# Earlier copy and folding of the first contraction block in the tensor and scalar engine schedules

A Trainium2 kernel in raw Bass, reviewed for correctness before it was run.

## The reference

~~~python
import numpy as np
import jax
import jax.numpy as jnp
def _softmax(x, axis=-1):
    return jax.nn.softmax(x, axis=axis)
def _gelu(x):
    return jax.nn.gelu(x, approximate=True)
def _silu(x):
    return jax.nn.silu(x)
def _sigmoid(x):
    return jax.nn.sigmoid(x)
def _layernorm(x, axis=-1, eps=1e-05):
    m = jnp.mean(x, axis=axis, keepdims=True)
    v = jnp.var(x, axis=axis, keepdims=True)
    return (x - m) / jnp.sqrt(v + eps)
def _scatter_add(tgt, idx, src, axis=0):
    return tgt.at[idx].add(src)
def _segment_sum(src, seg, n):
    return jax.ops.segment_sum(src, seg, n)
kernel_name = 'mk_dlrm_tower_d1_rec_r8_a25f33'
def setup_inputs(seed: int=0):
    np.random.seed(seed)
    _w = jnp.asarray
    def _rec_inputs():
        import jax
        import jax.numpy as jnp
        _tk = jax.random.key(seed)
        dense_ctx = jax.random.normal(jax.random.fold_in(_tk, 190), (512, 16), jnp.float32)
        ids = jnp.stack([jax.random.randint(jax.random.fold_in(_tk, 200 + f), (512,), 0, v, jnp.int32) for f, v in enumerate([125000, 125000, 125000, 1250, 1000, 12500, 12500, 12500, 1250, 1250, 1000, 1250, 1250, 1000, 1250, 1250, 1000, 1250, 1250, 1000, 1250, 1250, 1250, 1250, 1250, 12500, 1250, 12500, 12500, 1250, 12500, 1250])], axis=1)
        tbl_0 = 0.05 * jax.random.normal(jax.random.fold_in(_tk, 500 + 0), (125000, 64), jnp.float32)
        tbl_1 = 0.05 * jax.random.normal(jax.random.fold_in(_tk, 500 + 1), (125000, 64), jnp.float32)
        tbl_2 = 0.05 * jax.random.normal(jax.random.fold_in(_tk, 500 + 2), (125000, 64), jnp.float32)
        tbl_3 = 0.05 * jax.random.normal(jax.random.fold_in(_tk, 500 + 3), (1250, 64), jnp.float32)
        tbl_4 = 0.05 * jax.random.normal(jax.random.fold_in(_tk, 500 + 4), (1000, 64), jnp.float32)
        tbl_5 = 0.05 * jax.random.normal(jax.random.fold_in(_tk, 500 + 5), (12500, 64), jnp.float32)
        tbl_6 = 0.05 * jax.random.normal(jax.random.fold_in(_tk, 500 + 6), (12500, 64), jnp.float32)
        tbl_7 = 0.05 * jax.random.normal(jax.random.fold_in(_tk, 500 + 7), (12500, 64), jnp.float32)
        tbl_8 = 0.05 * jax.random.normal(jax.random.fold_in(_tk, 500 + 8), (1250, 64), jnp.float32)
        tbl_9 = 0.05 * jax.random.normal(jax.random.fold_in(_tk, 500 + 9), (1250, 64), jnp.float32)
        tbl_10 = 0.05 * jax.random.normal(jax.random.fold_in(_tk, 500 + 10), (1000, 64), jnp.float32)
        tbl_11 = 0.05 * jax.random.normal(jax.random.fold_in(_tk, 500 + 11), (1250, 64), jnp.float32)
        tbl_12 = 0.05 * jax.random.normal(jax.random.fold_in(_tk, 500 + 12), (1250, 64), jnp.float32)
        tbl_13 = 0.05 * jax.random.normal(jax.random.fold_in(_tk, 500 + 13), (1000, 64), jnp.float32)
        tbl_14 = 0.05 * jax.random.normal(jax.random.fold_in(_tk, 500 + 14), (1250, 64), jnp.float32)
        tbl_15 = 0.05 * jax.random.normal(jax.random.fold_in(_tk, 500 + 15), (1250, 64), jnp.float32)
        tbl_16 = 0.05 * jax.random.normal(jax.random.fold_in(_tk, 500 + 16), (1000, 64), jnp.float32)
        tbl_17 = 0.05 * jax.random.normal(jax.random.fold_in(_tk, 500 + 17), (1250, 64), jnp.float32)
        tbl_18 = 0.05 * jax.random.normal(jax.random.fold_in(_tk, 500 + 18), (1250, 64), jnp.float32)
        tbl_19 = 0.05 * jax.random.normal(jax.random.fold_in(_tk, 500 + 19), (1000, 64), jnp.float32)
        tbl_20 = 0.05 * jax.random.normal(jax.random.fold_in(_tk, 500 + 20), (1250, 64), jnp.float32)
        tbl_21 = 0.05 * jax.random.normal(jax.random.fold_in(_tk, 500 + 21), (1250, 64), jnp.float32)
        tbl_22 = 0.05 * jax.random.normal(jax.random.fold_in(_tk, 500 + 22), (1250, 64), jnp.float32)
        tbl_23 = 0.05 * jax.random.normal(jax.random.fold_in(_tk, 500 + 23), (1250, 64), jnp.float32)
        tbl_24 = 0.05 * jax.random.normal(jax.random.fold_in(_tk, 500 + 24), (1250, 64), jnp.float32)
        tbl_25 = 0.05 * jax.random.normal(jax.random.fold_in(_tk, 500 + 25), (12500, 64), jnp.float32)
        tbl_26 = 0.05 * jax.random.normal(jax.random.fold_in(_tk, 500 + 26), (1250, 64), jnp.float32)
        tbl_27 = 0.05 * jax.random.normal(jax.random.fold_in(_tk, 500 + 27), (12500, 64), jnp.float32)
        tbl_28 = 0.05 * jax.random.normal(jax.random.fold_in(_tk, 500 + 28), (12500, 64), jnp.float32)
        tbl_29 = 0.05 * jax.random.normal(jax.random.fold_in(_tk, 500 + 29), (1250, 64), jnp.float32)
        tbl_30 = 0.05 * jax.random.normal(jax.random.fold_in(_tk, 500 + 30), (12500, 64), jnp.float32)
        tbl_31 = 0.05 * jax.random.normal(jax.random.fold_in(_tk, 500 + 31), (1250, 64), jnp.float32)
        _rk = jax.random.fold_in(_tk, 7)
        W_top1 = 0.0606339 * jax.random.normal(jax.random.fold_in(_tk, 801), (272, 512), jnp.float32)
        W_top2 = 0.0441942 * jax.random.normal(jax.random.fold_in(_tk, 802), (512, 256), jnp.float32)
        W_top3 = 0.0625 * jax.random.normal(jax.random.fold_in(_tk, 803), (256, 1), jnp.float32)
        b_top1 = jnp.zeros((512,), jnp.float32)
        b_top2 = jnp.zeros((256,), jnp.float32)
        return (dense_ctx, ids, tbl_0, tbl_1, tbl_2, tbl_3, tbl_4, tbl_5, tbl_6, tbl_7, tbl_8, tbl_9, tbl_10, tbl_11, tbl_12, tbl_13, tbl_14, tbl_15, tbl_16, tbl_17, tbl_18, tbl_19, tbl_20, tbl_21, tbl_22, tbl_23, tbl_24, tbl_25, tbl_26, tbl_27, tbl_28, tbl_29, tbl_30, tbl_31, W_top1, b_top1, W_top2, b_top2, W_top3)
    dense_ctx, ids, tbl_0, tbl_1, tbl_2, tbl_3, tbl_4, tbl_5, tbl_6, tbl_7, tbl_8, tbl_9, tbl_10, tbl_11, tbl_12, tbl_13, tbl_14, tbl_15, tbl_16, tbl_17, tbl_18, tbl_19, tbl_20, tbl_21, tbl_22, tbl_23, tbl_24, tbl_25, tbl_26, tbl_27, tbl_28, tbl_29, tbl_30, tbl_31, W_top1, b_top1, W_top2, b_top2, W_top3 = _rec_inputs()
    def _L0_rec_setup():
        import jax, jax.numpy as jnp
        import numpy as np
        NUM_COLS = 32
        EMBED_DIM = 64
        LAYER_DIMS = [128, 128]
        BATCH = 1024
        def _cin_layer(X, prev_x, W, b):
            bsz, m, d = X.shape
            h = prev_x.shape[1]
            x_i = jnp.einsum('bmd,bhd->bmhd', X, prev_x).reshape(bsz, m * h, d)
            x_i = jnp.einsum('oc,bcd->bod', W, x_i) + b[None, :, None]
            return x_i
        key = jax.random.key(seed)
        k_x, k_w0, k_w1 = jax.random.split(key, 3)
        X = jax.random.normal(k_x, (BATCH, NUM_COLS, EMBED_DIM), dtype=jnp.float32)
        in0 = NUM_COLS * NUM_COLS
        in1 = NUM_COLS * LAYER_DIMS[0]
        W0 = jax.random.normal(k_w0, (LAYER_DIMS[0], in0), dtype=jnp.float32) * (1.0 / np.sqrt(in0))
        b0 = jnp.zeros((LAYER_DIMS[0],), dtype=jnp.float32)
        W1 = jax.random.normal(k_w1, (LAYER_DIMS[1], in1), dtype=jnp.float32) * (1.0 / np.sqrt(in1))
        b1 = jnp.zeros((LAYER_DIMS[1],), dtype=jnp.float32)
        return {'X': X, 'W0': W0, 'b0': b0, 'W1': W1, 'b1': b1}
    _L0_rec_all = _L0_rec_setup()
    _L0_rec_in = {k: v for k, v in _L0_rec_all.items() if k in ('W0', 'b0', 'W1', 'b1')}
    del _L0_rec_all
    return {'dense_ctx': dense_ctx, 'ids': ids, 'tbl_0': tbl_0, 'tbl_1': tbl_1, 'tbl_2': tbl_2, 'tbl_3': tbl_3, 'tbl_4': tbl_4, 'tbl_5': tbl_5, 'tbl_6': tbl_6, 'tbl_7': tbl_7, 'tbl_8': tbl_8, 'tbl_9': tbl_9, 'tbl_10': tbl_10, 'tbl_11': tbl_11, 'tbl_12': tbl_12, 'tbl_13': tbl_13, 'tbl_14': tbl_14, 'tbl_15': tbl_15, 'tbl_16': tbl_16, 'tbl_17': tbl_17, 'tbl_18': tbl_18, 'tbl_19': tbl_19, 'tbl_20': tbl_20, 'tbl_21': tbl_21, 'tbl_22': tbl_22, 'tbl_23': tbl_23, 'tbl_24': tbl_24, 'tbl_25': tbl_25, 'tbl_26': tbl_26, 'tbl_27': tbl_27, 'tbl_28': tbl_28, 'tbl_29': tbl_29, 'tbl_30': tbl_30, 'tbl_31': tbl_31, 'W_top1': W_top1, 'b_top1': b_top1, 'W_top2': W_top2, 'b_top2': b_top2, 'W_top3': W_top3, 'L0_rec_W0': _L0_rec_in['W0'], 'L0_rec_b0': _L0_rec_in['b0'], 'L0_rec_W1': _L0_rec_in['W1'], 'L0_rec_b1': _L0_rec_in['b1']}
def reference(dense_ctx, ids, tbl_0, tbl_1, tbl_2, tbl_3, tbl_4, tbl_5, tbl_6, tbl_7, tbl_8, tbl_9, tbl_10, tbl_11, tbl_12, tbl_13, tbl_14, tbl_15, tbl_16, tbl_17, tbl_18, tbl_19, tbl_20, tbl_21, tbl_22, tbl_23, tbl_24, tbl_25, tbl_26, tbl_27, tbl_28, tbl_29, tbl_30, tbl_31, W_top1, b_top1, W_top2, b_top2, W_top3, L0_rec_W0, L0_rec_b0, L0_rec_W1, L0_rec_b1):
    import jax
    import jax.numpy as jnp
    def _L0_rec_ref(X, W0, b0, W1, b1):
        import jax, jax.numpy as jnp
        import numpy as np
        NUM_COLS = 32
        EMBED_DIM = 64
        LAYER_DIMS = [128, 128]
        BATCH = 1024
        def _cin_layer(X, prev_x, W, b):
            bsz, m, d = X.shape
            h = prev_x.shape[1]
            x_i = jnp.einsum('bmd,bhd->bmhd', X, prev_x).reshape(bsz, m * h, d)
            x_i = jnp.einsum('oc,bcd->bod', W, x_i) + b[None, :, None]
            return x_i
        prev_x = X
        cin_outs = []
        for W, b in ((W0, b0), (W1, b1)):
            x_i = _cin_layer(X, prev_x, W, b)
            cin_outs.append(x_i.sum(axis=2))
            prev_x = x_i
        return jnp.concatenate(cin_outs, axis=1)
    e = jnp.stack([tbl_0[ids[:, 0]], tbl_1[ids[:, 1]], tbl_2[ids[:, 2]], tbl_3[ids[:, 3]], tbl_4[ids[:, 4]], tbl_5[ids[:, 5]], tbl_6[ids[:, 6]], tbl_7[ids[:, 7]], tbl_8[ids[:, 8]], tbl_9[ids[:, 9]], tbl_10[ids[:, 10]], tbl_11[ids[:, 11]], tbl_12[ids[:, 12]], tbl_13[ids[:, 13]], tbl_14[ids[:, 14]], tbl_15[ids[:, 15]], tbl_16[ids[:, 16]], tbl_17[ids[:, 17]], tbl_18[ids[:, 18]], tbl_19[ids[:, 19]], tbl_20[ids[:, 20]], tbl_21[ids[:, 21]], tbl_22[ids[:, 22]], tbl_23[ids[:, 23]], tbl_24[ids[:, 24]], tbl_25[ids[:, 25]], tbl_26[ids[:, 26]], tbl_27[ids[:, 27]], tbl_28[ids[:, 28]], tbl_29[ids[:, 29]], tbl_30[ids[:, 30]], tbl_31[ids[:, 31]]], axis=1)
    z = _L0_rec_ref(e, L0_rec_W0, L0_rec_b0, L0_rec_W1, L0_rec_b1)
    z = z.reshape(z.shape[0], -1)
    h = jnp.concatenate([z, dense_ctx], axis=1)
    h = jnp.maximum(h @ W_top1 + b_top1, 0.0)
    h = jnp.maximum(h @ W_top2 + b_top2, 0.0)
    y = h @ W_top3
    return y
_drawn_inputs = setup_inputs
def setup_inputs(seed=0):
    import zlib
    import numpy as np
    out = dict(_drawn_inputs(seed))
    spreads = {'b_top1': (0.0, 1.364),
     'b_top2': (0.0, 0.551),
     'L0_rec_b0': (0.0, 0.1),
     'L0_rec_b1': (0.0, 0.1)}
    factors = {'tbl_0': 8.0,
     'tbl_1': 8.0,
     'tbl_2': 8.0,
     'tbl_3': 8.0,
     'tbl_4': 8.0,
     'tbl_5': 8.0,
     'tbl_6': 8.0,
     'tbl_7': 8.0,
     'tbl_8': 8.0,
     'tbl_9': 8.0,
     'tbl_10': 8.0,
     'tbl_11': 8.0,
     'tbl_12': 8.0,
     'tbl_13': 8.0,
     'tbl_14': 8.0,
     'tbl_15': 8.0,
     'tbl_16': 8.0,
     'tbl_17': 8.0,
     'tbl_18': 8.0,
     'tbl_19': 8.0,
     'tbl_20': 8.0,
     'tbl_21': 8.0,
     'tbl_22': 8.0,
     'tbl_23': 8.0,
     'tbl_24': 8.0,
     'tbl_25': 8.0,
     'tbl_26': 8.0,
     'tbl_27': 8.0,
     'tbl_28': 8.0,
     'tbl_29': 8.0,
     'tbl_30': 8.0,
     'tbl_31': 8.0,
     'L0_rec_W0': 8.0,
     'L0_rec_W1': 5.645,
     'dense_ctx': 3.35}
    for name, (base, spread) in spreads.items():
        noise = np.random.default_rng([zlib.crc32(name.encode()), seed]).standard_normal(out[name].shape)
        drawn = base * np.exp(spread * noise) if base else spread * noise
        out[name] = jnp.asarray(drawn.astype(out[name].dtype))
    for name, factor in factors.items():
        out[name] = (out[name] * factor).astype(out[name].dtype)
    return out
~~~

## The kernel before

This version passed the check below.

~~~python
import concourse.bass as bass
from concourse import mybir
from contextlib import ExitStack
import numpy as np
B = 512
M = 32
D = 64
O = 128
HALF = M // 2
SHIFTS = 4
LAST = 4
QUART = HALF // 2
GRAM = QUART
OUTER, INNER, SQUARE, NEXT = 0, 16, 24, 32
NEAR = QUART * (QUART + 1) // 2
FAR = HALF
PAIRS = NEAR + 2 * FAR
COLS = PAIRS + GRAM + 1
VCOLS = NEAR + 1 + FAR
WIDE_Z = HALF + QUART
NEAR_X, FAR_X = QUART * WIDE_Z, QUART * HALF
UNIT = 32
SUB = UNIT // 2
GROUP = 8
UNITS = 4
CHUNK = UNIT * UNITS
CHUNKS = B // CHUNK
ALL = CHUNKS * UNITS
PER_GATHER = 128 // M
TILES = UNIT // PER_GATHER
NARROW = 1
BLOCKS = [(u, 2) for u in range(0, ALL - 2, 2)] + [(ALL - 2, 1), (ALL - 1, 1)]
TOP1, TOP2 = 512, 256
DENSE = 16
BANK = 512
W1_PARTS = (0, 2, 8, 16, 24, 32)
def build(nc, table, ids, base, w1t, w0p, w0x, w0g, cin_b, top1, top1d, top2, top3, b_top, dense, out):
    F32, I32 = mybir.dt.float32, mybir.dt.int32
    ALU, ACT = mybir.AluOpType, mybir.ActivationFunctionType
    with ExitStack() as ctx:
        def sb(name, cols, dt=F32):
            return ctx.enter_context(nc.sbuf_tensor(name, [128, cols], dt))
        def sem(name):
            return ctx.enter_context(nc.semaphore(name))
        def at(t, col, dims, part=0, parts=128):
            row = t[:, :].ap[0][0]
            return bass.AP(t[:, :].tensor, part * row + col, [[row, parts]] + dims)
        t_sb = sb("t_sb", 2 * COLS * CHUNK)
        coef = sb("coef", M * (NEAR_X + FAR_X))
        coef_t_at = COLS * CHUNK
        rows = sb("rows", UNITS * TILES * D)
        prod = [sb(f"prod{n}", SUB // 2 * 4 * COLS) for n in range(4)]
        xx = [sb(f"xx{n}", SUB * M) for n in range(2)]
        w1_sb = sb("w1_sb", M * O)
        w0g_sb = sb("w0g_sb", GRAM * O)
        ident = sb("ident", 128)
        stack = [sb(f"stack{n}", UNIT * n) for n in (1, 2)]
        acc_sb = [sb(f"acc_sb{n}", 2 * O) for n in range(2)]
        hid1 = [sb(f"hid1_{n}", TOP1) for n in range(2)]
        hid2 = [sb(f"hid2_{n}", TOP2) for n in range(2)]
        y_sb = sb("y_sb", B)
        cin_bias = sb("cin_bias", 4)
        top_bias = sb("top_bias", 6)
        top3_sb = sb("top3_sb", 2)
        idx = sb("idx", ALL * TILES, I32)
        cross = coef
        far_at = M * NEAR_X
        near_in, far_in = 0, 2 * 4 * (NEAR + 1)
        cross_in = far_in + 2 * 2 * 4 * FAR
        base_in = cross_in + 2 * 4 * QUART * WIDE_Z
        ids_in = base_in + idx.shape[1]
        w0p_at = coef_t_at + 128 * VCOLS
        w0x_at = w0p_at + 2 * 4 * VCOLS
        top1_at, top1d_at = 0, 2 * TOP1
        top2_at = top1d_at + TOP1
        dense_at = top2_at + 4 * TOP2
        z_at = dense_at + B
        psum = ctx.enter_context(nc.psum_tensor("psum", [128, 8 * BANK], F32))
        def bank(n, col=0, cols=BANK, part=0, parts=128):
            return psum[part:part + parts, n * BANK + col:n * BANK + col + cols]
        XT = (0, 6)
        ACC = 1
        TG = 2
        TOP = 7
        Z_BANK = [TOP] * 6 + [XT[0]] * 3
        C_BANKS = (TOP, ACC, TG, TG + 1)
        W_BANKS = (TG, TG + 1, TG + 2, TG + 3, ACC, TOP)
        ids_in_sb = sem("ids_in_sb")
        w0p_in_sb, w0x_in_sb = sem("w0p_in_sb"), sem("w0x_in_sb")
        w1_in_sb = [sem(f"w1_in_sb{n}") for n in range(len(W1_PARTS) - 1)]
        small_in_sb = sem("small_in_sb")
        top_in_sb = sem("top_in_sb")
        w0g_in_sb = sem("w0g_in_sb")
        idx_ready = sem("idx_ready")
        ident_zero, ident_ready = sem("ident_zero"), sem("ident_ready")
        gathered = [[sem(f"gathered{s}_{g}") for g in range(2)] for s in range(UNITS)]
        xt_done = sem("xt_done")
        xx_ready = sem("xx_ready")
        gram_ready = sem("gram_ready")
        prod_ready = sem("prod_ready")
        fills_ready = sem("fills_ready")
        w0_ready = sem("w0_ready")
        bias_ready = sem("bias_ready")
        t_done = sem("t_done")
        t_copied = [sem(f"t_copied{p}") for p in range(2)]
        packed = [sem(f"packed{b}") for b in range(len(BLOCKS))]
        block_done = sem("block_done")
        acc_copied = sem("acc_copied")
        z_done, z_copied = sem("z_done"), sem("z_copied")
        stack_ready = sem("stack_ready")
        u_done = sem("u_done")
        u_copied = sem("u_copied")
        fold_step = sem("fold_step")
        coef_tr = sem("coef_tr")
        coef_ready = [sem(f"coef_ready{n}") for n in range(2)]
        l1_done, l1_ready = sem("l1_done"), sem("l1_ready")
        l2_done, l2_ready = sem("l2_done"), sem("l2_ready")
        l3_done, l3_ready = sem("l3_done"), sem("l3_ready")
        stored = sem("stored")
        SLOTS = [(n, 2) for n in range(0, M, 2)]
        STEPS_W = (("near", 0), ("near", 1), ("far", 0), ("far", 1), ("near", 2), ("near", 3))
        for kind, n in STEPS_W:
            SLOTS += [(QUART * n + x, 2) for x in range(0, QUART, 2)] if kind == "near" else [(HALF * n + x, 4) for x in range(0, HALF, 4)]
        FIRST = M // 2
        V_GROUPS = -(-VCOLS // 4)
        COPIER = [int(n >= 5 and n % 3 == 2) for n in range(V_GROUPS)]
        FOLD_ALL = 12
        TOP_DMAS = 6
        def wait(eng, s, n):
            if n > 0:
                eng.wait_ge(s, n)
        block = ctx.enter_context(nc.Block())
        def t_at(u):
            return u // UNITS % 2 * COLS * CHUNK + u % UNITS * UNIT
        def copier(group, p):
            return int(p == 1 and (group % 2 == 1 if 8 <= group < 4 * (ALL - 1) else group < 8 or group % 4 > 1))
        def copied(n, groups):
            return sum(copier(i, p) == n if i // 4 >= NARROW else p == n == 0 for i in range(groups) for p in range(2))
        def transpose_rows(pe, u, g):
            pe.wait_ge(gathered[u % UNITS][g], 16 * TILES // 2 * (u // UNITS + 1))
            for ready in (xx_ready, prod_ready):
                wait(pe, ready, 2 * (u - 1) + g + 1)
            for t in range(TILES // 4):
                c = (u % UNITS * TILES + TILES // 2 * g + 2 * t) * D
                last = pe.matmul(bank(XT[g], 128 * t, 128), rows[:, c:c + 2 * D], ident[:, :],
                                 is_transpose=True, start=True, stop=True)
            last.then_inc(xt_done, 1)
        def narrow_group(pe, u, v):
            g = v // 2
            p, x0 = prod[2 * (u % 2) + g], g * SUB // 2 * M
            for n in range(GROUP // 2):
                j = GROUP // 2 * (v % 2) + n
                x = x0 + j * M
                for k in range(2):
                    for e in range(2):
                        y = (4 * j + 2 * k + e) * COLS
                        for r in range(2):
                            last = pe.matmul(bank(TG + 2 * (v % 2) + r, n * COLS, COLS, 32 * (2 * e + k), M),
                                             xx[u % 2][D * r:D * (r + 1), x:x + M],
                                             p[D * r:D * (r + 1), y:y + COLS], start=True, stop=True)
            return last
        def wide_group(pe, u, v):
            g = v // 2
            p, x0 = prod[2 * (u % 2) + g], g * SUB // 2 * M
            for n in range(2):
                for i in range(2):
                    j = 4 * (v % 2) + 2 * i + n
                    x, y = x0 + j * M, 4 * j * COLS
                    for k in range(2):
                        for r in range(2):
                            last = pe.matmul(bank(TG + 2 * (v % 2) + r, 2 * n * COLS, 2 * COLS, 32 * (2 * i + k), M),
                                             xx[u % 2][D * r:D * (r + 1), x:x + M],
                                             p[D * r:D * (r + 1), y + 2 * k * COLS:y + 2 * (k + 1) * COLS],
                                             start=True, stop=True)
            return last
        def t_group(pe, u, v):
            if v % 2 == 0:
                pe.wait_ge(gram_ready, 2 * u + v // 2 + 1)
                pe.wait_ge(prod_ready, 2 * u + v // 2 + 1)
            for n in range(2):
                wait(pe, t_copied[n], copied(n, 4 * u + v - 1))
            last = (narrow_group if u < NARROW else wide_group)(pe, u, v)
            last.then_inc(t_done, 1)
        def t_half(pe, u, g):
            t_group(pe, u, 2 * g)
            t_group(pe, u, 2 * g + 1)
        def copy_t(eng, copy, n, u, v):
            if u == UNITS and v < 2:
                eng.wait_ge(coef_tr, V_GROUPS)
            if u >= 2 * UNITS:
                eng.wait_ge(block_done, (u - 2 * UNITS) // 2 + 1)
            eng.wait_ge(t_done, 4 * u + v + 1)
            if u < NARROW:
                src = at(psum, (TG + 2 * (v % 2)) * BANK, [[1, COLS], [BANK, 2], [COLS, GROUP // 2]])
                dst = at(t_sb, t_at(u) + v * GROUP // 2, [[CHUNK, COLS], [SUB, 2], [1, GROUP // 2]])
                copy(dst, src).then_inc(t_copied[n], 1)
            for p in range(2 if u >= NARROW else 0):
                if copier(4 * u + v, p) != n:
                    continue
                for e in range(2):
                    src = at(psum, (TG + 2 * (v % 2)) * BANK + e * COLS, [[1, COLS], [BANK, 2], [2 * COLS, 2]], D * p, D)
                    dst = at(t_sb, t_at(u) + v * GROUP + 4 * p, [[CHUNK, COLS], [2, 2], [1, 2]], D * e, D)
                    last = copy(dst, src)
                last.then_inc(t_copied[n], 1)
        def act_copy_t(act, u, v):
            copy_t(act, lambda o, i: act.activation(o, i, ACT.Copy), 0, u, v)
        def dve_copy_t(dve, u, v):
            copy_t(dve, dve.tensor_copy, 1, u, v)
        def act_xx(act, u, g):
            act.wait_ge(xt_done, 2 * u + g + 1)
            wait(act, t_done, 4 * (u - 2) + 2 * (g + 1))
            x0 = g * SUB // 2 * M
            act.activation(xx[u % 2][:, x0:x0 + SUB // 2 * M], bank(XT[g], 0, SUB // 2 * M), ACT.Copy).then_inc(xx_ready, 1)
        def act_gram(act, u, g):
            act.wait_ge(xx_ready, 2 * u + g + 1)
            wait(act, t_done, 4 * (u - 2) + 2 * (g + 1))
            src = at(xx[u % 2], g * SUB // 2 * M, [[GRAM, 2 * SUB], [1, GRAM]])
            dst = at(prod[2 * (u % 2) + g], PAIRS, [[COLS, 2 * SUB], [1, GRAM]])
            act.activation(dst, src, ACT.Copy).then_inc(gram_ready, 1)
        def products(dve, u, g):
            p, x, x0 = prod[2 * (u % 2) + g], xx[u % 2], g * SUB // 2 * M
            dve.wait_ge(xt_done, 2 * u + g + 1)
            dve.wait_ge(xx_ready, 2 * u + g + 1)
            wait(dve, t_done, 4 * (u - 2) + 2 * (g + 1))
            def pairs(col, out, first, a, second, b):
                return dve.tensor_tensor(at(p, col, out), at(psum, XT[g] * BANK + a, first), at(x, x0 + b, second), ALU.mult)
            pairs(OUTER, [[COLS, 2 * SUB], [4, 4], [1, 4]], [[QUART, 2 * SUB], [1, 4], [0, 4]], 0,
                  [[QUART, 2 * SUB], [0, 4], [1, 4]], 4)
            pairs(INNER, [[COLS, 2 * SUB], [4, 2], [2, 2], [1, 2]], [[QUART, 2 * SUB], [4, 2], [1, 2], [0, 2]], 0,
                  [[QUART, 2 * SUB], [4, 2], [0, 2], [1, 2]], 2)
            pairs(SQUARE, [[COLS, 2 * SUB], [1, QUART]], [[QUART, 2 * SUB], [1, QUART]], 0,
                  [[QUART, 2 * SUB], [1, QUART]], 0)
            pairs(NEXT, [[COLS, 2 * SUB], [1, 4]], [[QUART, 2 * SUB], [2, 4]], 0, [[QUART, 2 * SUB], [2, 4]], 1)
            pairs(NEAR, [[COLS, 2 * SUB], [1, 2 * FAR]], [[HALF, SUB], [1, QUART], [0, QUART]], 0,
                  [[HALF, SUB], [0, QUART], [1, QUART]], QUART).then_inc(prod_ready, 1)
        Z_HALF, Z_QUART = (QUART, 0, 0, 0), (0, HALF, HALF, HALF)
        def w_bank(n):
            return W_BANKS[n % len(W_BANKS)]
        def w_bank_free(pe, n):
            wait(pe, u_copied, n - len(W_BANKS) + 1)
        def pair_products(pe, n):
            x0, count = SLOTS[n]
            w_bank_free(pe, n)
            if n == 0:
                pe.wait_ge(w0_ready, 1)
            for x in range(x0, x0 + count):
                if x in W1_PARTS:
                    pe.wait_ge(w1_in_sb[W1_PARTS.index(x)], 16)
                last = pe.matmul(bank(w_bank(n), (x - x0) * 4 * VCOLS, 4 * VCOLS), w1_sb[:, x * O:(x + 1) * O],
                                 at(t_sb, w0p_at + x // HALF * 4 * VCOLS, [[1, 4 * VCOLS]]), start=True, stop=True)
            last.then_inc(u_done, 1)
        def near_products(pe, n):
            x0, count = SLOTS[n]
            w_bank_free(pe, n)
            if n == FIRST:
                pe.wait_ge(w0_ready, 2)
            for x in range(x0, x0 + count):
                last = pe.matmul(bank(w_bank(n), (x - x0) * NEAR_X, NEAR_X), w1_sb[:, x * O:(x + 1) * O],
                                 at(t_sb, w0x_at + x // QUART * NEAR_X, [[1, NEAR_X]]), start=True, stop=True)
            last.then_inc(u_done, 1)
        def far_products(pe, n):
            x0, count = SLOTS[n]
            w_bank_free(pe, n)
            q = x0 // QUART ^ 1
            for x in range(x0, x0 + count):
                last = pe.matmul(bank(w_bank(n), (x - x0) * FAR_X, FAR_X), w1_sb[:, x * O:(x + 1) * O],
                                 at(t_sb, w0x_at + q * NEAR_X + Z_HALF[q], [[WIDE_Z, QUART], [1, HALF]]), start=True, stop=True)
            last.then_inc(u_done, 1)
        def copy_pairs(act, n):
            act.wait_ge(u_done, n + 1)
            src = at(psum, w_bank(n) * BANK, [[4 * VCOLS, 2], [VCOLS, 4], [1, VCOLS]])
            dst = at(t_sb, coef_t_at + SLOTS[n][0], [[1, 2], [M, 4], [128, VCOLS]])
            act.activation(dst, src, ACT.Copy).then_inc(u_copied, 1)
        def copy_cross(act, n):
            x0, count = SLOTS[n]
            c, size = (x0 * NEAR_X, 2 * NEAR_X) if count == 2 else (far_at + x0 * FAR_X, 4 * FAR_X)
            act.wait_ge(u_done, n + 1)
            act.activation(cross[:, c:c + size], bank(w_bank(n), 0, size), ACT.Copy).then_inc(u_copied, 1)
        def add_cross(dve, col, block, field, dims, src, src_dims):
            dst = coef_t_at + col * 128 + M * block + field
            return dve.tensor_tensor(at(t_sb, dst, dims), at(t_sb, dst, dims), at(cross, src, src_dims), ALU.add)
        def near_parts(q):
            k, e = divmod(q, 2)
            if q in (0, 3):
                return [(0, QUART if q == 0 else 0, WIDE_Z)]
            return [(Z_HALF[q], HALF * (1 - k), HALF), (Z_QUART[q], HALF * k + QUART * (1 - e), QUART)]
        def fold_near(dve, q, second):
            YS, XS, block, x = WIDE_Z, NEAR_X, 2 * (q % 2) + q // 2, q * QUART
            for z, f, n in near_parts(q):
                def add(col, dims, x_n, y_n, strides):
                    return add_cross(dve, col, block, f, [[128 * d, c] for d, c in dims] + [[1, n]],
                                     (x + x_n) * XS + y_n * YS + z, [[d, c] for d, (_, c) in zip(strides, dims)] + [[1, n]])
                add(OUTER, [(4, 4), (1, 4)], *((4, 0, (YS, XS)) if second else (0, 4, (XS, YS))))
                for m in (0, 4):
                    add(INNER + m, [(2, 2), (1, 2)], *((m + 2, m, (YS, XS)) if second else (m, m + 2, (XS, YS))))
                last = add(NEXT, [(1, 4)], *((1, 0) if second else (0, 1)), (2 * XS + 2 * YS,))
                if not second:
                    last = add(SQUARE, [(1, QUART)], 0, 0, (XS + YS,))
            last.then_inc(fold_step, 1)
        def fold_far(dve, k, second):
            def add(col, blocks, dims, x, a, src_dims):
                block = [[M * (blocks[1] - blocks[0]), len(blocks)]]
                return add_cross(dve, NEAR + 1 + col, blocks[0], HALF * (1 - k), block + dims + [[1, HALF]],
                                 far_at + (HALF * k + x) * FAR_X + a * HALF, src_dims + [[1, HALF]])
            for half in range(1 if k == 0 else 2):
                blocks, step = ((0, 1, 2, 3), 2) if k == 0 else ((1 - half, 3 - half), 4)
                if second:
                    for n in range(2):
                        last = add(n * QUART, blocks, [[128, QUART]], QUART, 2 * half + n, [[step * HALF, len(blocks)], [FAR_X, QUART]])
                else:
                    last = add(0, blocks, [[128, FAR]], 2 * half, 0, [[step * FAR_X, len(blocks)], [HALF, FAR]])
            last.then_inc(fold_step, 1)
        def copied_w(dve, step):
            dve.wait_ge(u_copied, FIRST + 4 * (step + 1))
        def transpose_coef(pe, n):
            if n == 0:
                pe.wait_ge(fold_step, FOLD_ALL)
            if n >= 4:
                pe.wait_ge(coef_ready[COPIER[n - 4]], COPIER[:n - 3].count(COPIER[n - 4]))
            for i in range(4 * n, min(4 * n + 4, VCOLS)):
                c = coef_t_at + i * 128
                last = pe.matmul(bank(C_BANKS[n % 4], (i - 4 * n) * 128, 128), t_sb[:, c:c + 128],
                                 ident[:, :], is_transpose=True, start=True, stop=True)
            last.then_inc(coef_tr, 1)
        def copy_coef(eng, copy, n):
            c = min(4, VCOLS - 4 * n) * O
            eng.wait_ge(coef_tr, n + 1)
            copy(coef[:, 4 * n * O:4 * n * O + c], bank(C_BANKS[n % 4], 0, c)).then_inc(coef_ready[COPIER[n]], 1)
        PARTS = (0, 13, 25, NEAR + 1, VCOLS)
        T_COL = [*range(NEAR), COLS - 1, *range(NEAR, NEAR + FAR)]
        def pack(sp, b):
            u, units = BLOCKS[b]
            for n in range(2):
                wait(sp, t_copied[n], copied(n, 4 * (u + units)))
            for e in range(2):
                for k in range(2):
                    dims = [[CHUNK, FAR], [1, units * UNIT]]
                    c, p = t_at(u) + NEAR * CHUNK, 2 * M * e + HALF * (1 - k)
                    sp.dma_start(at(t_sb, c, dims, p + M * (1 - k), HALF),
                                 at(t_sb, c + FAR * CHUNK, dims, p + M * k, HALF)).then_inc(packed[b], 16)
        def contract(pe, b, part):
            u, units = BLOCKS[b]
            if part == 0:
                for n in range(2):
                    wait(pe, t_copied[n], copied(n, 4 * (u + units)))
                wait(pe, acc_copied, b)
                for i in range(GRAM):
                    contract_tile(pe, b, i, GRAM, 0, PAIRS + i, w0g_sb[:, i * O:(i + 1) * O])
            if part == 3:
                pe.wait_ge(packed[b], 4 * 16)
            for i in range(PARTS[part], PARTS[part + 1]):
                last = contract_tile(pe, b, i, VCOLS, 1, T_COL[i], coef[:, i * O:(i + 1) * O])
            if part == 3:
                last.then_inc(block_done, 1)
        def contract_tile(pe, b, i, n, half, col, w):
            u, units = BLOCKS[b]
            width = units * UNIT
            places = 128 // width
            c, j = t_at(u) + col * CHUNK, i % places * width
            return pe.matmul(bank(ACC, half * O, O, j, width), t_sb[:, c:c + width], w,
                             start=i < places, stop=i >= n - places, tile_position=(0, j))
        def copy_acc(eng, copy, b):
            eng.wait_ge(block_done, b + 1)
            wait(eng, z_done, b - 1)
            copy(acc_sb[b % 2][:, :], bank(ACC, 0, 2 * O)).then_inc(acc_copied, 1)
        def z_out(b, n):
            width = BLOCKS[b][1] * UNIT
            return bank(Z_BANK[b], 2 * O + n * width, width)
        def sum_z(pe, b):
            if b == 0:
                pe.wait_ge(stack_ready, 2)
            pe.wait_ge(acc_copied, b + 1)
            if Z_BANK[b] == TOP:
                wait(pe, l3_ready, b // 2)
            wait(pe, z_copied, b)
            for n in range(2):
                last = pe.matmul(z_out(b, n), acc_sb[b % 2][:, n * O:(n + 1) * O], stack[BLOCKS[b][1] - 1][:, :],
                                 start=True, stop=True)
            last.then_inc(z_done, 1)
        def copy_z(act, b):
            act.wait_ge(z_done, b + 1)
            u, units = BLOCKS[b]
            for n in range(2):
                last = act.activation(at(w1_sb, z_at + n * B + u * UNIT, [[1, units * UNIT]]), z_out(b, n),
                                      ACT.Identity, bias=cin_bias[:, 2 + n:3 + n])
            last.then_inc(z_copied, 1)
        END = CHUNKS - 1
        L1_LAST = [bank(TG + j, 0, CHUNK) for j in range(TOP1 // 128)]
        L2_LAST = [bank(XT[0], 0, CHUNK), bank(ACC, 0, CHUNK)]
        L3_LAST = bank(TG, 0, CHUNK, 0, 1)
        Z_BLOCKS = [sum(u < UNITS * (c + 1) for u, units in BLOCKS) for c in range(CHUNKS)]
        def l1_out(c, j):
            return L1_LAST[j] if c == END else bank(TOP, j * CHUNK, CHUNK)
        def l2_out(c, j):
            return L2_LAST[j] if c == END else bank(TOP, j * CHUNK, CHUNK)
        def l3_out(c):
            return L3_LAST if c == END else bank(TOP, 2 * CHUNK, CHUNK, 0, 1)
        def l1(pe, c):
            if c == 0:
                pe.wait_ge(top_in_sb, TOP_DMAS * 16)
            def dense_part(j):
                pe.matmul(l1_out(c, j), w1_sb[:, top1d_at + 128 * j:top1d_at + 128 * (j + 1)],
                          w1_sb[:, dense_at + c * CHUNK:dense_at + (c + 1) * CHUNK], start=True, stop=False)
            for j in range(TOP1 // 128 if c == END else 0):
                dense_part(j)
            pe.wait_ge(z_copied, Z_BLOCKS[c])
            for j in range(TOP1 // 128):
                if c < END:
                    dense_part(j)
                for n in range(2):
                    w, z = top1_at + n * TOP1 + 128 * j, z_at + n * B + c * CHUNK
                    last = pe.matmul(l1_out(c, j), w1_sb[:, w:w + 128], w1_sb[:, z:z + CHUNK], start=False, stop=(n == 1))
                if c == END or j == TOP1 // 128 - 1:
                    last.then_inc(l1_done, 1)
        def l1_relu(act, c):
            for j in range(TOP1 // 128):
                act.wait_ge(l1_done, c + 1 + (j if c == END else 0))
                act.activation(hid1[c % 2][:, j * CHUNK:(j + 1) * CHUNK], l1_out(c, j), ACT.Relu,
                               bias=top_bias[:, j:j + 1]).then_inc(l1_ready, 1)
        def l2(pe, c):
            for j in range(TOP2 // 128):
                for n in range(TOP1 // 128):
                    if j == 0 and (c == END or n == 0):
                        pe.wait_ge(l1_ready, TOP1 // 128 * c + (n + 1 if c == END else TOP1 // 128))
                    w = top2_at + n * TOP2 + 128 * j
                    last = pe.matmul(l2_out(c, j), w1_sb[:, w:w + 128], hid1[c % 2][:, n * CHUNK:(n + 1) * CHUNK],
                                     start=(n == 0), stop=(n == 3))
                if c == END or j == TOP2 // 128 - 1:
                    last.then_inc(l2_done, 1)
        def l2_relu(act, c):
            for j in range(TOP2 // 128):
                act.wait_ge(l2_done, c + 1 + (j if c == END else 0))
                act.activation(hid2[c % 2][:, j * CHUNK:(j + 1) * CHUNK], l2_out(c, j), ACT.Relu,
                               bias=top_bias[:, 4 + j:5 + j]).then_inc(l2_ready, 1)
        def l3(pe, c):
            for n in range(TOP2 // 128):
                if c == END or n == 0:
                    pe.wait_ge(l2_ready, TOP2 // 128 * c + (n + 1 if c == END else TOP2 // 128))
                last = pe.matmul(l3_out(c), top3_sb[:, n:n + 1], hid2[c % 2][:, n * CHUNK:(n + 1) * CHUNK],
                                 start=(n == 0), stop=(n == 1))
            last.then_inc(l3_done, 1)
        def copy_y(act, c):
            act.wait_ge(l3_done, c + 1)
            act.activation(y_sb[0:1, c * CHUNK:(c + 1) * CHUNK], l3_out(c), ACT.Copy).then_inc(l3_ready, 1)
        EVEN, LATE = 12, 9
        def top_step(u, n):
            c = (u - n) // UNITS
            return c if 0 <= c < END - 1 and u == UNITS * c + n else None
        @block.sync
        def _(sp):
            sp.dma_start(at(t_sb, ids_in, [[1, idx.shape[1]]]).bitcast(I32), ids).then_inc(ids_in_sb, 16)
            sp.dma_start(at(t_sb, near_in, [[1, cross_in - near_in]]), w0p).then_inc(w0p_in_sb, 16)
            for n, (x0, x1) in enumerate(zip(W1_PARTS, W1_PARTS[1:])):
                sp.dma_start(w1_sb[:, x0 * O:x1 * O], w1t[:, x0 * O:x1 * O]).then_inc(w1_in_sb[n], 16)
            sp.dma_start(at(t_sb, cross_in, [[1, base_in - cross_in]]), w0x).then_inc(w0x_in_sb, 16)
            sp.dma_start(cin_bias[:, 0:2], cin_b).then_inc(small_in_sb, 16)
            sp.dma_start(top_bias[:, :], b_top).then_inc(small_in_sb, 16)
            sp.dma_start(w0g_sb[:, :], w0g).then_inc(w0g_in_sb, 16)
            sp.wait_ge(u_done, len(SLOTS))
            sp.dma_start(top3_sb[:, :], top3).then_inc(top_in_sb, 16)
            pack(sp, 0)
            sp.wait_ge(t_done, 4 * 3)
            sp.dma_start(w1_sb[:, top1_at:top1_at + TOP1], top1[:, 0:TOP1]).then_inc(top_in_sb, 16)
            sp.wait_ge(t_done, 4 * 4)
            sp.dma_start(w1_sb[:, top1_at + TOP1:top1_at + 2 * TOP1], top1[:, TOP1:2 * TOP1]).then_inc(top_in_sb, 16)
            pack(sp, 1)
            sp.wait_ge(t_done, 4 * 5)
            sp.dma_start(w1_sb[:, top2_at:top2_at + 4 * TOP2], top2).then_inc(top_in_sb, 16)
            sp.wait_ge(t_done, 4 * 6)
            sp.dma_start(w1_sb[:, top1d_at:top1d_at + TOP1], top1d).then_inc(top_in_sb, 16)
            sp.dma_start(w1_sb[:, dense_at:dense_at + B], dense).then_inc(top_in_sb, 16)
            for b in range(2, len(BLOCKS)):
                pack(sp, b)
            sp.wait_ge(l3_ready, CHUNKS)
            sp.dma_start(out, y_sb[0:1, :]).then_inc(stored, 16)
            sp.wait_ge(stored, 16)
        @block.gpsimd
        def _(pool):
            pool.memset(ident[:, :], 0.0).then_inc(ident_zero, 1)
            pool.wait_ge(ident_zero, 1)
            pool.affine_select(out=ident[:, :], in_=ident[:, :], compare_op=ALU.not_equal, fill=1.0, base=0,
                               pattern=[[-1, 128]], channel_multiplier=1).then_inc(ident_ready, 1)
            pool.wait_ge(idx_ready, 1)
            for u in range(ALL):
                s = u % UNITS
                for n in range(TILES):
                    if u >= UNITS and n % (TILES // 2) == 0:
                        pool.wait_ge(xt_done, 2 * (u - UNITS) + n // (TILES // 2) + 1)
                    c = (s * TILES + n) * D
                    g = u * TILES + n
                    pool.indirect_dma_start(rows[:, c:c + D], None, table[:, :],
                                            bass.IndirectOffsetOnAxis(ap=idx[:, g:g + 1], axis=0))\
                        .then_inc(gathered[s][n // (TILES // 2)], 16)
        @block.tensor
        def _(pe):
            pe.wait_ge(ident_ready, 1)
            for n in range(10):
                pe.matmul(bank(TG, 0, 128), ident[:, :], ident[:, :], start=True, stop=True)
            for n in range(FIRST):
                if n == 9:
                    transpose_rows(pe, 0, 0)
                pair_products(pe, n)
            transpose_rows(pe, 0, 1)
            for step, (kind, _) in enumerate(STEPS_W):
                for n in range(FIRST + 4 * step, FIRST + 4 * (step + 1)):
                    (near_products if kind == "near" else far_products)(pe, n)
                    if n in (FIRST + 6, FIRST + 10):
                        transpose_rows(pe, 1, (FIRST + 6, FIRST + 10).index(n))
                    if n == FIRST + 21:
                        transpose_rows(pe, 2, 0)
            pe.wait_ge(u_copied, len(SLOTS))
            pe.wait_ge(fills_ready, 1)
            for v in range(4):
                t_group(pe, 0, v)
            for n in range(V_GROUPS):
                if n == C_BANKS.index(TG):
                    pe.wait_ge(t_copied[0], copied(0, 3))
                transpose_coef(pe, n)
                if n == 10:
                    transpose_rows(pe, 2, 1)
            for n in range(2):
                wait(pe, coef_ready[n], COPIER.count(n))
            pe.wait_ge(w0g_in_sb, 16)
            t_half(pe, 1, 0)
            t_half(pe, 1, 1)
            for u in range(2, EVEN):
                b = u // 2 - 1
                for g in range(2):
                    if b == 0:
                        contract(pe, b, 2 * (u % 2) + g)
                    if u < LATE:
                        transpose_rows(pe, u + 1, g)
                    t_half(pe, u, g)
                    if b > 0:
                        contract(pe, b, 2 * (u % 2) + g)
                    if g == 0 and top_step(u, 7) is not None:
                        l1(pe, top_step(u, 7))
                    if u >= LATE:
                        transpose_rows(pe, u + 1, g)
                    if g == 1 and top_step(u, 7) is not None:
                        l2(pe, top_step(u, 7))
                    if g == 0 and top_step(u, 8) is not None:
                        l3(pe, top_step(u, 8))
                if u % 2 == 0 and b >= 1:
                    sum_z(pe, b - 1)
            t_half(pe, 12, 0)
            l3(pe, 1)
            contract(pe, 5, 0)
            transpose_rows(pe, 13, 0)
            sum_z(pe, 4)
            t_half(pe, 12, 1)
            contract(pe, 5, 1)
            contract(pe, 5, 2)
            transpose_rows(pe, 13, 1)
            t_half(pe, 13, 0)
            contract(pe, 5, 3)
            transpose_rows(pe, 14, 0)
            sum_z(pe, 5)
            t_half(pe, 13, 1)
            l1(pe, 2)
            transpose_rows(pe, 14, 1)
            t_half(pe, 14, 0)
            contract(pe, 6, 0)
            contract(pe, 6, 1)
            transpose_rows(pe, 15, 0)
            t_half(pe, 14, 1)
            contract(pe, 6, 2)
            transpose_rows(pe, 15, 1)
            contract(pe, 6, 3)
            t_half(pe, 15, 0)
            for part in range(4):
                contract(pe, 7, part)
            t_half(pe, 15, 1)
            sum_z(pe, 6)
            l2(pe, 2)
            contract(pe, 8, 0)
            contract(pe, 8, 1)
            sum_z(pe, 7)
            contract(pe, 8, 2)
            l3(pe, 2)
            contract(pe, 8, 3)
            sum_z(pe, 8)
            l1(pe, 3)
            l2(pe, 3)
            l3(pe, 3)
        @block.scalar
        def _(act):
            def plain(o, i):
                return act.activation(o, i, ACT.Copy)
            act.dma_start(at(t_sb, base_in, [[1, idx.shape[1]]]).bitcast(I32), base).then_inc(ids_in_sb, 16)
            for n in range(FIRST):
                if n == 9:
                    act_xx(act, 0, 0)
                    act_gram(act, 0, 0)
                copy_pairs(act, n)
            act_xx(act, 0, 1)
            act_gram(act, 0, 1)
            for n in range(FIRST, len(SLOTS)):
                if n in (FIRST + 7, FIRST + 11):
                    act_xx(act, 1, (FIRST + 7, FIRST + 11).index(n))
                    act_gram(act, 1, (FIRST + 7, FIRST + 11).index(n))
                copy_cross(act, n)
            for g in range(2):
                act_copy_t(act, 0, 2 * g)
                act_copy_t(act, 0, 2 * g + 1)
            for n in range(V_GROUPS):
                if COPIER[n] == 0:
                    copy_coef(act, plain, n)
                if n == 10:
                    act_xx(act, 2, 0)
                    act_gram(act, 2, 0)
            act.wait_ge(bias_ready, 1)
            def copies(u, g):
                act_copy_t(act, u, 2 * g)
                act_copy_t(act, u, 2 * g + 1)
            def fields_in(u, g):
                act_xx(act, u, g)
                act_gram(act, u, g)
            act_xx(act, 2, 1)
            copies(1, 0)
            act_gram(act, 2, 1)
            copies(1, 1)
            for u in range(2, EVEN):
                if u % 2 == 0 and u >= 4:
                    copy_acc(act, plain, u // 2 - 2)
                for g in range(2):
                    if u < LATE:
                        fields_in(u + 1, g)
                    copies(u, g)
                    if g == 0 and top_step(u, 7) is not None:
                        l1_relu(act, top_step(u, 7))
                    if u >= LATE:
                        fields_in(u + 1, g)
                    if g == 1 and top_step(u, 7) is not None:
                        l2_relu(act, top_step(u, 7))
                    if g == 0 and top_step(u, 8) is not None:
                        copy_y(act, top_step(u, 8))
                if u % 2 == 0 and u >= 4:
                    copy_z(act, u // 2 - 2)
            copy_acc(act, plain, 4)
            copies(12, 0)
            copy_y(act, 1)
            fields_in(13, 0)
            copy_z(act, 4)
            copies(12, 1)
            fields_in(13, 1)
            copies(13, 0)
            copy_acc(act, plain, 5)
            fields_in(14, 0)
            copy_z(act, 5)
            copies(13, 1)
            fields_in(14, 1)
            l1_relu(act, 2)
            copies(14, 0)
            fields_in(15, 0)
            copies(14, 1)
            fields_in(15, 1)
            copy_acc(act, plain, 6)
            copies(15, 0)
            copies(15, 1)
            copy_z(act, 6)
            l2_relu(act, 2)
            copy_z(act, 7)
            copy_y(act, 2)
            copy_z(act, 8)
            l1_relu(act, 3)
            l2_relu(act, 3)
            copy_y(act, 3)
        @block.vector
        def _(dve):
            dve.wait_ge(ids_in_sb, 32)
            n = idx.shape[1]
            dve.tensor_tensor(idx[:, :], at(t_sb, ids_in, [[1, n]]).bitcast(I32),
                              at(t_sb, base_in, [[1, n]]).bitcast(I32), ALU.add).then_inc(idx_ready, 1)
            dve.wait_ge(w0p_in_sb, 16)
            for n, c, w, by in ((NEAR + 1, 0, near_in, 0), (FAR, NEAR + 1, far_in, 4 * FAR)):
                size = 4 * n * (2 if by else 1)
                last = dve.tensor_tensor(at(t_sb, w0p_at + c, [[4 * VCOLS, 2], [VCOLS, 4], [1, n]]),
                                         at(t_sb, w, [[by, 2], [n, 4], [1, n]]),
                                         at(t_sb, w + size, [[by, 2], [n, 4], [1, n]]), ALU.add)
            last.then_inc(w0_ready, 1)
            for n in range(8):
                last = dve.memset(at(prod[n // 2], COLS * (1 + SUB * (n % 2)) - 1, [[COLS, SUB]]), 1.0)
            last.then_inc(fills_ready, 1)
            dve.wait_ge(fills_ready, 1)
            products(dve, 0, 0)
            dve.wait_ge(w0x_in_sb, 16)
            n = 4 * QUART * WIDE_Z
            dve.tensor_tensor(at(t_sb, w0x_at, [[1, n]]), at(t_sb, cross_in, [[1, n]]),
                              at(t_sb, cross_in + n, [[1, n]]), ALU.add).then_inc(w0_ready, 1)
            products(dve, 0, 1)
            dve.wait_ge(ident_ready, 1)
            dve.tensor_tensor(stack[1][:, :], ident[:, 0:2 * UNIT], ident[:, 2 * UNIT:4 * UNIT], ALU.add)\
                .then_inc(stack_ready, 1)
            dve.wait_ge(stack_ready, 1)
            dve.tensor_tensor(stack[0][:, :], stack[1][:, 0:UNIT], stack[1][:, UNIT:2 * UNIT], ALU.add)\
                .then_inc(stack_ready, 1)
            dve.wait_ge(small_in_sb, 32)
            dve.tensor_scalar(cin_bias[:, 2:4], cin_bias[:, 0:2], float(D), None, ALU.mult).then_inc(bias_ready, 1)
            copied_w(dve, 0)
            fold_near(dve, 0, False)
            dve.wait_ge(fold_step, 1)
            fold_near(dve, 0, True)
            copied_w(dve, 1)
            fold_near(dve, 1, False)
            dve.wait_ge(fold_step, 3)
            fold_near(dve, 1, True)
            products(dve, 1, 0)
            copied_w(dve, 2)
            fold_far(dve, 0, False)
            dve.wait_ge(fold_step, 5)
            fold_far(dve, 0, True)
            copied_w(dve, 3)
            fold_far(dve, 1, False)
            dve.wait_ge(fold_step, 7)
            fold_far(dve, 1, True)
            copied_w(dve, 4)
            fold_near(dve, 2, False)
            dve.wait_ge(fold_step, 9)
            fold_near(dve, 2, True)
            copied_w(dve, 5)
            fold_near(dve, 3, False)
            dve.wait_ge(fold_step, 11)
            fold_near(dve, 3, True)
            products(dve, 1, 1)
            for n in range(V_GROUPS):
                if COPIER[n] == 1:
                    copy_coef(dve, dve.tensor_copy, n)
            for v in range(4):
                dve_copy_t(dve, 1, v)
            products(dve, 2, 0)
            products(dve, 2, 1)
            for u in range(2, ALL - 1):
                for g in range(2):
                    dve_copy_t(dve, u, 2 * g + 1)
                    products(dve, u + 1, g)
            copy_acc(dve, dve.tensor_copy, 7)
            dve_copy_t(dve, ALL - 1, 2)
            dve_copy_t(dve, ALL - 1, 3)
            copy_acc(dve, dve.tensor_copy, 8)
def _near():
    out = np.zeros((2, 2, NEAR, 2), np.int64)
    for e in range(2):
        for k in range(2):
            at = [(a, 4 + b) for a in range(4) for b in range(4)]
            at += [(4 * n + a, 4 * n + 2 + b) for n in range(2) for a in range(2) for b in range(2)]
            at += [(h, h) for h in range(QUART)] + [(2 * h, 2 * h + 1) for h in range(4)]
            out[e, k] = np.array(at) + HALF * k + QUART * e
    return out.reshape(4, NEAR, 2)
def _far():
    out = np.zeros((2, 2, 2, FAR, 2), np.int64)
    for x_half in range(2):
        k = 1 - x_half
        for e in range(2):
            for half in range(2):
                a = QUART // 2 * e + 2 * half
                out[x_half, e, k ^ half] = [(HALF * k + a + m // QUART, HALF * k + QUART + m % QUART) for m in range(FAR)]
    return out.reshape(2, 4, FAR, 2)
def _cross():
    out = np.zeros((4, QUART, WIDE_Z, 2), np.int64)
    for q in range(4):
        other = [HALF * (1 - q // 2) + n for n in range(HALF)]
        near = [(q ^ 1) * QUART + n for n in range(QUART)]
        for y in range(QUART):
            out[q, y] = [(q * QUART + y, z) for z in (near + other if q == 0 else other + near)]
    return out
def kernel(**inputs):
    import concourse.bacc as bacc
    from concourse import mybir as _mybir
    from concourse.bass_utils import run_bass_kernel_spmd
    a = {name: np.asarray(x) for name, x in inputs.items()}
    tables = [a[f"tbl_{f}"] for f in range(M)]
    starts = np.cumsum([0] + [t.shape[0] for t in tables])[:-1].astype(np.int32)
    ids = np.concatenate([
        a["ids"][:NARROW * UNIT].reshape(NARROW, 2, TILES // 2, PER_GATHER, M).transpose(3, 4, 0, 2, 1).reshape(128, -1),
        a["ids"][NARROW * UNIT:].reshape(-1, TILES // 2, 2, 2, 2, M).transpose(2, 4, 5, 0, 1, 3).reshape(128, -1)], axis=1)
    base = np.ascontiguousarray(np.broadcast_to(np.tile(starts, PER_GATHER)[:, None], ids.shape))
    w0 = a["L0_rec_W0"].reshape(O, M, M)
    w1 = a["L0_rec_W1"].reshape(O, M, O)
    def both(at):
        return np.stack([w0[:, at[..., 0], at[..., 1]], w0[:, at[..., 1], at[..., 0]]], axis=1)
    near = _near()
    w0n = np.zeros((O, 2, 4, NEAR + 1), w0.dtype)
    w0n[..., :NEAR] = both(near)
    w0n[:, 1, :, :NEAR][:, near[..., 0] == near[..., 1]] = 0
    w0n[:, 0, 0, NEAR] = a["L0_rec_b0"]
    w0p = np.concatenate([w0n.reshape(O, -1), both(_far()).reshape(O, -1)], axis=1)
    w0x = both(_cross())
    w0g = w0.reshape(O, M, 2, 2, GRAM).transpose(3, 2, 1, 4, 0).reshape(128, GRAM * O)
    arrays = {
        "table": np.concatenate(tables, axis=0),
        "ids": ids,
        "base": base,
        "w1t": w1.transpose(2, 1, 0).reshape(O, M * O),
        "w0p": w0p,
        "w0x": w0x.reshape(O, -1),
        "w0g": w0g,
        "cin_b": np.stack([a["L0_rec_b0"], a["L0_rec_b1"]], axis=1),
        "top1": a["W_top1"][:2 * O].reshape(2, O, TOP1).transpose(1, 0, 2).reshape(O, -1),
        "top1d": np.pad(a["W_top1"][2 * O:], ((0, 128 - DENSE), (0, 0))),
        "top2": a["W_top2"].reshape(4, 128, TOP2).transpose(1, 0, 2).reshape(128, -1),
        "top3": a["W_top3"].reshape(2, 128).T,
        "b_top": np.concatenate([a["b_top1"].reshape(4, 128), a["b_top2"].reshape(2, 128)], axis=0).T,
        "dense": np.pad(a["dense_ctx"].T, ((0, 128 - DENSE), (0, 0))),
    }
    arrays = {name: np.ascontiguousarray(x) for name, x in arrays.items()}
    nc = bacc.Bacc("TRN2", target_bir_lowering=False, num_devices=1)
    args = [nc.dram_tensor(name, x.shape, _mybir.dt.from_np(x.dtype), kind="ExternalInput").ap()
            for name, x in arrays.items()]
    out = nc.dram_tensor("out", (4, B // 4), _mybir.dt.float32, kind="ExternalOutput").ap()
    build(nc, *args, out)
    r = run_bass_kernel_spmd(nc, [arrays], core_ids=[0])
    return r.results[0]["out"].reshape(B, 1)
~~~

## The change

The first block's accumulator should leave its PSUM bank sooner, so that the second block's contraction need not wait for it. The scalar engine therefore copies block 0's accumulator during unit 3, right after unit 4's fields, instead of at the top of unit 4. The tensor engine folds block 0 with `sum_z(pe, 0)` before the work of block 1 instead of after the first of its units. Later blocks keep their places, and the old conditions are narrowed to leave block 0 out.

~~~diff
--- before.py
+++ after.py
@@ -524,8 +524,10 @@
             t_half(pe, 1, 0)
             t_half(pe, 1, 1)
             for u in range(2, EVEN):
                 b = u // 2 - 1
+                if b == 1:
+                    sum_z(pe, 0)
                 for g in range(2):
                     if b == 0:
                         contract(pe, b, 2 * (u % 2) + g)
                     if u < LATE:
@@ -540,9 +542,9 @@
                     if g == 1 and top_step(u, 7) is not None:
                         l2(pe, top_step(u, 7))
                     if g == 0 and top_step(u, 8) is not None:
                         l3(pe, top_step(u, 8))
-                if u % 2 == 0 and b >= 1:
+                if u % 2 == 0 and b >= 2:
                     sum_z(pe, b - 1)
             t_half(pe, 12, 0)
             l3(pe, 1)
             contract(pe, 5, 0)
@@ -620,13 +622,15 @@
             copies(1, 0)
             act_gram(act, 2, 1)
             copies(1, 1)
             for u in range(2, EVEN):
-                if u % 2 == 0 and u >= 4:
+                if u % 2 == 0 and u >= 6:
                     copy_acc(act, plain, u // 2 - 2)
                 for g in range(2):
                     if u < LATE:
                         fields_in(u + 1, g)
+                    if (u, g) == (3, 1):
+                        copy_acc(act, plain, 0)
                     copies(u, g)
                     if g == 0 and top_step(u, 7) is not None:
                         l1_relu(act, top_step(u, 7))
                     if u >= LATE:
~~~

## The check

The check is the build for the chip, then a run in the instruction-level simulator with its race detector on. The run must end, and the outputs must be finite and agree with the reference within bounds. The ways it can end:

A. it passes
B. a data race: two accesses to the same memory (SBUF, PSUM or DRAM) that nothing orders, a PSUM bank conflict among them
C. a semaphore race: a wait that different increments can meet, or an increment or clear that is not ordered with a wait and can change what the wait sees
D. deadlock or hang: instructions wait on each other for ever, whether the build finds the cycle, the simulator stops, or the run times out
E. NaN or inf turns up in an output or on the way
F. wrong values: finite, but they differ from the reference by more than the check allows
G. a read of memory that was never written or still holds another tile's data, or an access out of bounds
H. the build refuses the kernel: no space, an operand or instruction that the hardware rules do not allow, or a check of the builder such as low-precision accumulation
I. the chip stops the program with an error

## The review, before the run

**Early accumulator copy, deadlock.** `copy_acc(act, plain, 0)` at `(u, g) == (3, 1)` waits for `block_done` 1. The tensor engine raises that in `contract(pe, 0, 3)`, which comes before `transpose_rows(pe, 4, 1)` and `t_half(pe, 3, 1)`. Just before the copy, `fields_in(4, 1)` needs `xt_done` 10, from that same `transpose_rows(4, 1)`. Neither depends on the copy, so there is no cycle. Its `z_done` wait is for -1 and is skipped.

**Copy count.** The old site now starts at `u >= 6`, so block 0 is copied once. `acc_copied` still goes up once per block.

**Bank ACC.** `contract(pe, 1, 0)` waits for `acc_copied` 1 before it writes. Safe.

**First fold at u = 4.** It waits for `stack_ready` 2 and `acc_copied` 1. It writes TOP columns 256 to 383. Earlier TOP users are the weight products and coefficient transposes, and both were drained through `u_copied` and `coef_ready`. Safe. The dense tower's `l1` does not use TOP before u = 7.

**How often the fold runs.** This place deserves the least trust. The tensor loop sets `b = u // 2 - 1`, so b is 1 at u = 4 and again at u = 5. The new line `if b == 1:` has no parity test, unlike the old `if u % 2 == 0 and b >= 1`. `sum_z(pe, 0)` is therefore issued twice. On the second trip:

- `acc_copied` 1 is already met.
- `wait(pe, l3_ready, b // 2)` and `wait(pe, z_copied, b)` are both for 0 and are skipped.
- The matmuls rewrite `z_out(0, n)`, the same 128 columns of TOP, and `z_done` goes to 2.

**Reader of those columns.** The scalar engine runs `copy_z(act, 0)` at the end of u = 4, after `wait_ge(z_done, 1)`. Two orders could make this safe, and neither exists:

- *Read before the second write.* The tensor engine would have to wait on something the scalar engine signals after `copy_z(0)`. Its last such wait is in `t_group(pe, 4, 3)`, for copies of groups 0 to 17. `contract(pe, 1, 1)` adds none, and the second `sum_z` adds only `acc_copied` 1, from unit 3.
- *Second write before the read.* The scalar engine's strongest waits there are `t_done` 20 and `z_done` 1. Both are met before the second fold is issued.

So a TensorE write and a ScalarE read of the same PSUM bytes are unordered. The Trainium skill's PSUM page also counts two engines in one bank and quadrant at once as a collision.

**Knock-on in the counts.** After the duplicate, `z_done` runs one ahead. `copy_z(act, 1)` waits for 2, which the second fold of block 0 already gave. It can then read TOP before `sum_z(pe, 1)` at the end of u = 6. Block 1 has the same width, hence the same columns, so it would take block 0's z. That is a second unordered pair, and with likely timing it gives finite wrong outputs. The first unordered pair comes earlier.

**Reuse of `acc_sb`.** `copy_acc(2)` overwrites `acc_sb[0]` after `block_done` 3, which follows the duplicate fold in tensor program order. Safe. The weakened `z_done` wait in `copy_acc(3)` is likewise covered by `block_done` 4.

**Semaphores.** All `z_done` increments come from one in-order engine and nothing clears it. The fault is a wrong count, not competing incrementers. Extra increments cannot block a `wait_ge`, so no hang follows.

**Unchanged.** Shapes, dtypes, partition starts, allocations, gathers and fills are untouched. The duplicate reads only written data, so no NaN, uninitialised read or build refusal is expected.

A: 3%, B: 88%, C: 3%, D: 1%, E: 0%, F: 4%, G: 0%, H: 1%, I: 0%

Forecast: B

## The result

The version failed with a data race.

~~~text
PsumBankConflict: PSUM bank conflict (core 0): PE WRITE(psum) and the earlier Activation READ(psum) both use PSUM bank 7, partitions 0-31, and nothing orders them: the earlier instruction is Activation instruction #127 and engine PE is only synchronized with Activation instructions through #117. Two engines may not access one 2048-byte PSUM bank within the same 32-partition quadrant at the same time, reads included and whether or not their bytes overlap (here partitions 0-127 on Activation and 0-127 on PE): the bank is one single-ported RAM per partition and the hardware does not arbitrate. On trn2 the NEFF runs to completion and NRT reports TRAINIUM_NC_ERROR_TYPE_PSUM_COLLISION (NRT_EXEC_COMPLETED_WITH_ERR, code 1004), a colliding read can return corrupted data and a colliding Activation or DVE write is mostly dropped; measured for every pairing of a PE write, an Activation read or write and a DVE read or write in one block, clean across quadrants and across banks. Order the two with a semaphore wait, or put them on different banks. (neuron-cc's scheduler fences such pairs, in a pass concourse does not run; Tile serializes the accesses to each PSUM bank.)
Prior Instruction I-3172 : ACT Activation out=[dt.float32@w1_sb_set+3584:[[4096, 128], [1, 64]]] in=[dt.float32@psum_set+3904:[[4096, 128], [1, 64]], dt.float32@cin_bias_set+3:[[4, 128], [1, 1]], 1, 0] func=ActivationFunctionType.Identity  update:S[z_copied]++1
Current Instruction I-1365 :  PE Matmult wait:S[acc_copied]>=1 out=[dt.float32@psum_set+3840:[[4096, 128], [1, 64]]] in=[dt.float32@stack2_set:[[64, 128], [1, 64]], dt.float32@acc_sb0_set:[[256, 128], [1, 128]]] start_tensor_calc=True stop_tensor_calc=True tile_size=(128, 128) tile_position=(0, 0) 
~~~

## The repair

A later version passed the same check. Against the failing version:

~~~diff
--- before.py
+++ after.py
@@ -525,7 +525,7 @@
             t_half(pe, 1, 1)
             for u in range(2, EVEN):
                 b = u // 2 - 1
-                if b == 1:
+                if u == 4:
                     sum_z(pe, 0)
                 for g in range(2):
                     if b == 0:
~~~

## Why

**The fault.** The tensor engine's loop computes `b = u // 2 - 1`, so `b` is 1 at u = 4 and again at u = 5. The new lines test only that:

`if b == 1:`
`sum_z(pe, 0)`

Block 0 is therefore folded twice. The line that folded block 0 before, `if u % 2 == 0 and b >= 1:`, had a parity test that let one trip of each pair through.

**The message, decoded.** The write is at psum + 3840 = 7 × 512 + 256, which is `z_out(0, 0)` in bank TOP. It waits for `acc_copied` >= 1 and reads `acc_sb0` with the two-unit stack, so it is the first matmul of a `sum_z(pe, 0)`. The read is at psum + 3904, which is `z_out(0, 1)`. It uses the bias at `cin_bias` column 3 and writes `w1_sb` + 3584 = `z_at` 3072 + B 512. That is the second activation of `copy_z(act, 0)`.

That read waits for `z_done` 1, which the first fold gives. A fold that follows the read without order must be the second one, at the start of u = 5.

**Why nothing orders them.** The second call waits only for `stack_ready` 2 and `acc_copied` 1. Its waits on `l3_ready` and `z_copied` are for 0 and are skipped. Before it, the tensor engine's latest wait on the scalar engine is in `t_group(pe, 4, 3)`, for the copies of groups 0 to 17.

After its last activation of group 17 the scalar engine issues:

- two activations in `fields_in(5, 1)`
- four for group 18, which is even, so it copies both halves
- two for group 19
- two in `copy_z(act, 0)`

That makes ten, and the tool's gap from #117 to #127 is ten.

**Second damage, not run.** The duplicate leaves `z_done` one ahead. `copy_z(act, 1)` waits for 2, and the second fold of block 0 already supplies that. The copy could then read TOP before `sum_z(pe, 1)` at the end of u = 6. Block 1 uses the same columns, so it would take block 0's z. The tool's report does not cover this pair.

**The repair.** The only changed line is `if u == 4:`, which issues the fold once. It removes the extra write to bank 7 and returns `z_done` to one increment per block. The next write to those columns is `sum_z(pe, 1)`, which waits for `z_copied` 1 and so follows `copy_z(act, 0)`. This cures the cause; it does not merely quiet the detector, and the repaired version passed.

**Lines with no part in it.** Moving `copy_acc(act, plain, 0)` to `(u, g) == (3, 1)`, and narrowing its old site to `u >= 6`, stand unchanged in the passing version. So does `b >= 2`, which is needed so that the old site does not fold block 0 again at the end of u = 4.

**Not settled.** What the outputs would have been is not shown. Nor is whether the early fold saves any time.

## On a chip

Yes, it can do harm. If the second fold overlaps the scalar engine's access to the same bank and quadrants, the Trainium skill's "PSUM — Partial Sum Buffer" page and the tool message say the run ends with a collision error (1004) and that the colliding read can return wrong data. By the code, the surplus `z_done` could also let block 1 take block 0's z with no error at all; neither effect was run on a chip.

## The review in hindsight

The review was right in letter and cause. The deciding step was to evaluate `b = u // 2 - 1` on each trip and note that "b is 1 at u = 4 and again at u = 5", while the replaced condition carried a parity test. It then found the second call's wait on `acc_copied` already met and those on `l3_ready` and `z_copied` skipped. It named `t_group(pe, 4, 3)`, with groups 0 to 17, as the last point where the tensor engine waits for the scalar engine, and the tool's #117 agrees with that.

The review speaks of the same PSUM bytes. The reported pair is in the same bank but in different columns, 3840 against 3904. The review covered that case too, by citing the rule on one bank and quadrant.

That a stale read by `copy_z(act, 1)` is possible follows from the code, but the tool's report does not confirm it.

## What to carry to other kernels

When a once-per-block call moves to another place in a loop, list the trips on which its new condition holds: an index made with `//` can keep its value for several trips. Count the increments the call makes over the whole loop, because one extra can let later `wait_ge` calls on that semaphore pass early. For a repeated PSUM write, look for a wait on the reader of the previous contents, and judge it by bank and quadrant, not by columns.
